# A change to a kernel

A Trainium2 kernel in raw Bass. Each change is traced through the code before it is run; then its result is given, and at the end why.

## The inputs

From the reference program:

~~~python
kernel_name = 'mk_dlrm_tower_d1_rec_r8_dc2d2c'
~~~

The reference program's inputs, by name, type and shape:

~~~text
r_dense: float32 [512, 128]
ids: int32 [512, 26]
tbl_0: float32 [1250, 128]
tbl_1: float32 [125000, 128]
tbl_2: float32 [1250, 128]
tbl_3: float32 [1250, 128]
tbl_4: float32 [1000, 128]
tbl_5: float32 [1250, 128]
tbl_6: float32 [1250, 128]
tbl_7: float32 [1000, 128]
tbl_8: float32 [1000, 128]
tbl_9: float32 [1250, 128]
tbl_10: float32 [1250, 128]
tbl_11: float32 [1000, 128]
tbl_12: float32 [1000, 128]
tbl_13: float32 [12500, 128]
tbl_14: float32 [1250, 128]
tbl_15: float32 [1000, 128]
tbl_16: float32 [1250, 128]
tbl_17: float32 [1250, 128]
tbl_18: float32 [1250, 128]
tbl_19: float32 [12500, 128]
tbl_20: float32 [1000, 128]
tbl_21: float32 [1000, 128]
tbl_22: float32 [1000, 128]
tbl_23: float32 [12500, 128]
tbl_24: float32 [1250, 128]
tbl_25: float32 [1000, 128]
W_top1: float32 [479, 512]
b_top1: float32 [512]
W_top2: float32 [512, 256]
b_top2: float32 [256]
W_top3: float32 [256, 1]
~~~

## The kernel

This version passes the check below.

~~~python
from contextlib import ExitStack
import concourse.bass as bass
from concourse import mybir
VOCABS = [1250, 125000, 1250, 1250, 1000, 1250, 1250, 1000, 1000, 1250, 1250, 1000, 1000, 12500, 1250, 1000,
          1250, 1250, 1250, 12500, 1000, 1000, 1000, 12500, 1250, 1000]
P = 128
B = 512
F = len(VOCABS)
HOT = [4, 7, 8, 11]
GATHERED = [f for f in range(F) if f not in HOT]
NH, NG = len(HOT), len(GATHERED)
V = F + 1
KH = 8
HP = VOCABS[HOT[0]] // KH
HALF = 64
TILE = 2 * HALF
TILES = B // TILE
HALVES = B // HALF
SLOT_HALVES = 4
CHUNKS = HALF * NG // P
PIECES = 4
PS = HALF // PIECES
GROUP = 4
GROUPS = PS // GROUP
QUAD = 32
SLOTS = (F + 3) // 4
H1, H2 = 512, 256
N1, N2 = H1 // P, H2 // P
BANK = 512
def program(nc, table, ids, row_base, dense_t, hot_table, hot_ids, hot_rows, w1_pairs, w1_dense, b1, w2, b2, w3, y):
    f32, f32r, i32, u32 = mybir.dt.float32, mybir.dt.float32r, mybir.dt.int32, mybir.dt.uint32
    ALU = mybir.AluOpType
    ACT = mybir.ActivationFunctionType
    with ExitStack() as ctx:
        def sb(name, shape, dt=f32):
            return ctx.enter_context(nc.sbuf_tensor(name, shape, dt))
        def ps(name, shape):
            return ctx.enter_context(nc.psum_tensor(name, shape, f32))
        def sem(name):
            return ctx.enter_context(nc.semaphore(name))
        ids_sb = sb("ids_sb", [P, HALVES, CHUNKS], i32)
        base_sb = sb("base_sb", [P, CHUNKS], i32)
        rows = sb("rows", [P, SLOT_HALVES, CHUNKS], i32)
        next_rows = sb("next_rows", [P, SLOT_HALVES, CHUNKS], i32)
        gathered = sb("gathered", [P, SLOT_HALVES, CHUNKS, P])
        ident = sb("ident", [P, P])
        hot_sb = sb("hot_sb", [HP, NH, KH, P])
        hot_high = sb("hot_high", [HP, NH, KH, P], f32r)
        hot_low = sb("hot_low", [HP, NH, KH, P], f32r)
        hot_ids_sb = sb("hot_ids_sb", [HP, NH, B], i32)
        hot_rows_sb = sb("hot_rows_sb", [HP, KH])
        onehot = sb("onehot", [HP, 2, KH, B], f32r)
        extra = sb("extra", [P, NH + 1, B])
        vecs = sb("vecs", [P, 2, HALF, QUAD])
        pairs = sb("pairs", [P, SLOTS, TILE])
        w1p_sb = sb("w1p_sb", [P, SLOTS, H1])
        w1d_sb = sb("w1d_sb", [P, H1])
        b1_sb = sb("b1_sb", [P, N1])
        w2_sb = sb("w2_sb", [P, N1, H2])
        b2_sb = sb("b2_sb", [P, N2])
        w3_sb = sb("w3_sb", [P, N2])
        h1_sb = sb("h1_sb", [P, N1, TILE])
        h2_sb = sb("h2_sb", [P, N2, TILE])
        y_sb = sb("y_sb", [1, B])
        turned = ps("turned", [P, PIECES, BANK])
        dots = ps("dots", [P, 2, GROUPS, P])
        spare = ps("spare", [P, 2, BANK])
        h1_ps = [spare[:, 0, 0:TILE], spare[:, 0, TILE:2 * TILE], spare[:, 1, 0:TILE], turned[:, 3, 0:TILE]]
        h2_ps = turned[:, 0:N2, 0:TILE]
        y_ps = turned[0:1, N2, 0:TILE]
        ids_in = sem("ids_in")
        base_in = sem("base_in")
        dense_in = sem("dense_in")
        hot_in = [sem(f"hot_in{f}") for f in range(NH)]
        hot_ids_in = [sem(f"hot_ids_in{f}") for f in range(NH)]
        hot_rows_in = sem("hot_rows_in")
        w1_in = sem("w1_in")
        w2_in = sem("w2_in")
        ident_zero = sem("ident_zero")
        ident_ready = sem("ident_ready")
        half_begun = sem("half_begun")
        rows_ready = sem("rows_ready")
        next_ready = sem("next_ready")
        landed = [sem(f"landed{c}") for c in range(SLOT_HALVES * CHUNKS)]
        ids_ready = sem("ids_ready")
        high_ready = sem("high_ready")
        low_ready = sem("low_ready")
        onehot_ready = sem("onehot_ready")
        found_ready = sem("found_ready")
        found_out = sem("found_out")
        turned_ready = sem("turned_ready")
        vecs_dve = sem("vecs_dve")
        vecs_act = sem("vecs_act")
        extra_cols = sem("extra_cols")
        dots_ready = sem("dots_ready")
        pad_zero = sem("pad_zero")
        pairs_dve = sem("pairs_dve")
        pairs_act = sem("pairs_act")
        h1_low = sem("h1_low")
        h1_mid = sem("h1_mid")
        pairs_free = sem("pairs_free")
        h1_dve = sem("h1_dve")
        h1_act = sem("h1_act")
        h2_sum = sem("h2_sum")
        h2_dve = sem("h2_dve")
        h2_act = sem("h2_act")
        y_sum = sem("y_sum")
        y_ready = sem("y_ready")
        stored = sem("stored")
        def piece_parts(k):
            lo, hi = k * PS * NG, (k + 1) * PS * NG
            whole, some = [], []
            for c in range(lo // P, -(-hi // P)):
                a, b = max(lo - c * P, 0), min(hi - c * P, P)
                if (a, b) == (0, P):
                    whole.append((c, a, b, c * P - lo))
                    continue
                if a == QUAD and b > 2 * QUAD:
                    some.append((c, a, 2 * QUAD, c * P + a - lo))
                    a = 2 * QUAD
                some.append((c, a, b, c * P + a - lo))
            return whole, some
        def evacuate(copy, half, k):
            src = turned[:, k, 0:PS * NG].rearrange("p (s f) -> p s f", f=NG)
            return copy(vecs[:, half, k * PS:(k + 1) * PS, 0:NG], src)
        def spread(copy, half, k, quads):
            for j in quads:
                for q in range(4):
                    n = (F - q + 3) // 4
                    s0 = half * HALF + k * PS + j
                    cols = dots[QUAD * j:QUAD * j + F, k % 2, :, V * j + 1 + q:V * j + 1 + q + 4 * (n - 1) + 1:4]
                    dst = pairs[QUAD * q:QUAD * q + F, 0:n, s0:s0 + PS - GROUP + 1:GROUP]
                    last = copy(dst, cols.rearrange("p g t -> p t g"))
            return last
        block = ctx.enter_context(nc.Block())
        @block.sync
        def _(sp):
            sp.dma_start(ids_sb[:, :, :], ids).then_inc(ids_in, 16)
            for f in range(NH):
                sp.dma_start(hot_sb[:, f, :, :], hot_table[:, f, :, :]).then_inc(hot_in[f], 16)
            sp.dma_start(extra[:, NH, :], dense_t).then_inc(dense_in, 16)
            sp.dma_start(w1p_sb[:, :, :], w1_pairs).then_inc(w1_in, 16)
            sp.dma_start(w1d_sb[:, :], w1_dense).then_inc(w1_in, 16)
            sp.dma_start(w2_sb[:, :, :], w2).then_inc(w2_in, 16)
            sp.wait_ge(next_ready, 1)
            for h in range(SLOT_HALVES):
                sp.wait_ge(turned_ready, PIECES * (h + 1))
                sp.wait_ge(rows_ready, 16 * (h + 1))
                sp.dma_start(rows[:, h, :], next_rows[:, h, :]).then_inc(rows_ready, 16)
            sp.wait_ge(y_ready, TILES)
            sp.dma_start(y, y_sb[:, :]).then_inc(stored, 16)
            sp.wait_ge(stored, 16)
        @block.gpsimd
        def _(pool):
            nc.gpsimd.memset(ident[:, :], 0.0).then_inc(ident_zero, 1)
            pool.wait_ge(ident_zero, 1)
            nc.gpsimd.affine_select(out=ident[:, :], in_=ident[:, :], compare_op=ALU.not_equal, fill=1.0,
                                    base=0, pattern=[[-1, P]], channel_multiplier=1).then_inc(ident_ready, 1)
            nc.gpsimd.memset(vecs[:, :, :, V:QUAD], 0.0).then_inc(pad_zero, 1)
            nc.gpsimd.memset(pairs[:, :, :], 0.0).then_inc(pairs_free, 1)
            with pool.Fori(0, TILES // 2) as u:
                for h in range(SLOT_HALVES):
                    pool.wait_ge(rows_ready, 16 * (h + 1) * u + 16)
                    pool.sem_inc(half_begun, 1)
                    for c in range(CHUNKS):
                        nc.gpsimd.indirect_dma_start(
                            gathered[:, h, c, :], None, table,
                            bass.IndirectOffsetOnAxis(rows[:, h, c:c + 1].bitcast(u32), 0),
                        ).then_inc(landed[h * CHUNKS + c], 16)
        @block.tensor
        def _(pe):
            def transposes(u, v, half, k):
                def one(c, a, b, col):
                    return nc.tensor.transpose(turned[:, k, col:col + b - a], gathered[a:b, 2 * v + half, c, :],
                                               ident[a:b, a:b])
                whole, some = piece_parts(k)
                for part in some[:1] + some[-1:] + whole:
                    pe.wait_ge(landed[(2 * v + half) * CHUNKS + part[0]], 16 * u + 16)
                    if part in whole:
                        one(*part)
                for part in some:
                    last = one(*part)
                last.then_inc(turned_ready, 1)
            def dot_products(t, half, k):
                n = 8 * t + 4 * half + k
                pe.wait_ge((vecs_dve, vecs_act)[k % 2], 4 * t + 2 * half + k // 2 + 1)
                if 4 * half + k >= 2:
                    pe.wait_ge(pairs_dve, n - 1)
                    pe.wait_ge(pairs_act, n - 1)
                for g in range(GROUPS):
                    at = k * PS + g * GROUP
                    group = vecs[:, half, at:at + GROUP, :]
                    last = nc.tensor.matmul(dots[:, k % 2, g, 0:GROUP * V], group.rearrange("p s v -> p (s v)"),
                                            group[:, :, 0:V], start=True, stop=True)
                last.then_inc(dots_ready, 1)
            def one_hot_lookups():
                for f in range(NH):
                    pe.wait_ge(high_ready, f + 1)
                    pe.wait_ge(low_ready, f + 1)
                    if f >= 2:
                        pe.wait_ge(found_out, f - 1)
                    for k in range(KH):
                        pe.wait_ge(onehot_ready, KH * f + k + 1)
                        for part in (hot_high, hot_low):
                            last = nc.tensor.matmul(spare[:, f % 2, :], part[:, f, k, :], onehot[:, f % 2, k, :],
                                                    start=k == 0 and part is hot_high,
                                                    stop=k == KH - 1 and part is hot_low)
                    last.then_inc(found_ready, 1)
            def mlp(t):
                dense = vecs[:, :, :, F].rearrange("p h s -> p (h s)")
                def dense_share(i):
                    nc.tensor.matmul(h1_ps[i], w1d_sb[:, i * P:(i + 1) * P], dense, start=True, stop=False)
                for i in (0, 2, 3):
                    dense_share(i)
                pe.wait_ge(pairs_dve, 8 * t + 8)
                pe.wait_ge(pairs_act, 8 * t + 8)
                for i in range(N1):
                    if i == 1:
                        dense_share(i)
                    for s in range(SLOTS):
                        last = nc.tensor.matmul(h1_ps[i], w1p_sb[:, s, i * P:(i + 1) * P], pairs[:, s, :],
                                                start=False, stop=s == SLOTS - 1)
                    if i:
                        last.then_inc((h1_low, h1_mid, pairs_free)[i - 1], 1)
                for i in range(N1):
                    if i == 0:
                        pe.wait_ge(h1_dve, 2 * t + 1)
                    if i == 2:
                        pe.wait_ge(h1_dve, 2 * t + 2)
                    if i == 3:
                        pe.wait_ge(h1_act, t + 1)
                    for o in range(N2):
                        last = nc.tensor.matmul(h2_ps[:, o, :], w2_sb[:, i, o * P:(o + 1) * P],
                                                h1_sb[:, i, :], start=i == 0, stop=i == N1 - 1)
                        if i == N1 - 1:
                            last.then_inc(h2_sum, 1)
                pe.wait_ge(h2_dve, t + 1)
                pe.wait_ge(h2_act, t + 1)
                for o in range(N2):
                    last = nc.tensor.matmul(y_ps, w3_sb[:, o:o + 1], h2_sb[:, o, :],
                                            start=o == 0, stop=o == N2 - 1)
                last.then_inc(y_sum, 1)
                pe.wait_ge(y_ready, t + 1)
            def half_tile(t, u, v, half):
                transposes(u, v, half, 0)
                for k in range(1, PIECES):
                    late = half == 1 and k == PIECES - 1
                    if not late:
                        transposes(u, v, half, k)
                    if k == 1 and half == 0:
                        pe.wait_ge(extra_cols, t + 1)
                    dot_products(t, half, k - 1)
                    if late:
                        transposes(u, v, half, k)
                dot_products(t, half, PIECES - 1)
            one_hot_lookups()
            pe.wait_ge(ident_ready, 1)
            pe.wait_ge(pad_zero, 1)
            pe.wait_ge(found_out, NH)
            pe.wait_ge(w1_in, 32)
            pe.wait_ge(w2_in, 64)
            with pe.Fori(0, TILES // 2) as u:
                for v in range(2):
                    t = 2 * u + v
                    half_tile(t, u, v, 0)
                    half_tile(t, u, v, 1)
                    mlp(t)
        @block.vector
        def _(dve):
            copy = nc.vector.tensor_copy
            def half_tile(t, half):
                def vectors(k):
                    dve.wait_ge(turned_ready, 8 * t + 4 * half + k + 1)
                    evacuate(copy, half, k).then_inc(vecs_dve, 1)
                def products(k):
                    dve.wait_ge(dots_ready, 8 * t + 4 * half + k + 1)
                    spread(copy, half, k, (0, 1)).then_inc(pairs_dve, 1)
                vectors(0)
                if half == 0:
                    dve.wait_ge(pairs_free, t + 1)
                products(0)
                vectors(2)
                products(1)
                products(2)
                products(PIECES - 1)
            def mlp(t):
                def relu(i):
                    return nc.vector.tensor_scalar(h1_sb[:, i, :], h1_ps[i], b1_sb[:, i:i + 1], 0.0,
                                                   ALU.add, ALU.max)
                dve.wait_ge(h1_low, t + 1)
                relu(0)
                relu(1).then_inc(h1_dve, 1)
                dve.wait_ge(h1_mid, t + 1)
                relu(2).then_inc(h1_dve, 1)
                dve.wait_ge(h2_sum, N2 * t + 1)
                nc.vector.tensor_scalar(h2_sb[:, 0, :], h2_ps[:, 0, :], b2_sb[:, 0:1], 0.0,
                                        ALU.add, ALU.max).then_inc(h2_dve, 1)
                dve.wait_ge(y_sum, t + 1)
                copy(y_sb[0:1, bass.ds(t * TILE, TILE)], y_ps).then_inc(y_ready, 1)
            dve.wait_ge(ids_in, 16)
            dve.wait_ge(base_in, 16)
            base_all = base_sb[:, :].unsqueeze(1).to_broadcast([P, SLOT_HALVES, CHUNKS])
            nc.vector.tensor_tensor(rows[:, :, :], ids_sb[:, 0:SLOT_HALVES, :], base_all,
                                    ALU.add).then_inc(rows_ready, 16)
            nc.vector.tensor_tensor(next_rows[:, :, :], ids_sb[:, SLOT_HALVES:HALVES, :], base_all,
                                    ALU.add).then_inc(next_ready, 1)
            dve.wait_ge(hot_rows_in, 16)
            for f in range(NH):
                dve.wait_ge(high_ready, f + 1)
                nc.vector.tensor_tensor(hot_low[:, f, :, :], hot_sb[:, f, :, :], hot_high[:, f, :, :].bitcast(f32),
                                        ALU.subtract).then_inc(low_ready, 1)
                dve.wait_ge(ids_ready, f + 1)
                if f >= 2:
                    dve.wait_ge(found_ready, f - 1)
                for k in range(KH):
                    nc.vector.tensor_scalar(onehot[:, f % 2, k, :], turned[0:HP, f, :], hot_rows_sb[:, k:k + 1],
                                            None, ALU.is_equal).then_inc(onehot_ready, 1)
            dve.wait_ge(w2_in, 64)
            with dve.Fori(0, TILES // 2) as u:
                for v in range(2):
                    half_tile(2 * u + v, 0)
                    half_tile(2 * u + v, 1)
                    mlp(2 * u + v)
        @block.scalar
        def _(act):
            def copy(dst, src):
                return nc.scalar.activation(dst, src, ACT.Copy)
            act.dma_start(base_sb[:, :], row_base).then_inc(base_in, 16)
            for f in range(NH):
                act.dma_start(hot_ids_sb[:, f, :], hot_ids[f:f + 1, :].to_broadcast([HP, B])
                              ).then_inc(hot_ids_in[f], 16)
                if f == 0:
                    act.dma_start(hot_rows_sb[:, :], hot_rows).then_inc(hot_rows_in, 16)
            act.dma_start(b1_sb[:, :], b1).then_inc(w2_in, 16)
            act.dma_start(b2_sb[:, :], b2).then_inc(w2_in, 16)
            act.dma_start(w3_sb[:, :], w3).then_inc(w2_in, 16)
            def half_tile(t, half):
                def vectors(k):
                    act.wait_ge(turned_ready, 8 * t + 4 * half + k + 1)
                    evacuate(copy, half, k).then_inc(vecs_act, 1)
                def products(k):
                    act.wait_ge(dots_ready, 8 * t + 4 * half + k + 1)
                    spread(copy, half, k, (2, 3)).then_inc(pairs_act, 1)
                if half == 0:
                    act.wait_ge(pairs_free, t + 1)
                    copy(vecs[:, :, :, NG:V].rearrange("p h s v -> p v (h s)"),
                         extra[:, :, bass.ds(t * TILE, TILE)]).then_inc(extra_cols, 1)
                vectors(1)
                products(0)
                products(1)
                vectors(3)
                products(2)
                products(PIECES - 1)
            def mlp(t):
                act.wait_ge(pairs_free, t + 2)
                nc.scalar.activation(h1_sb[:, 3, :], h1_ps[3], ACT.Relu, bias=b1_sb[:, 3:4]).then_inc(h1_act, 1)
                act.wait_ge(h2_sum, N2 * t + 2)
                nc.scalar.activation(h2_sb[:, 1, :], h2_ps[:, 1, :], ACT.Relu,
                                     bias=b2_sb[:, 1:2]).then_inc(h2_act, 1)
            for f in range(NH):
                act.wait_ge(hot_in[f], 16)
                copy(hot_high[:, f, :, :], hot_sb[:, f, :, :]).then_inc(high_ready, 1)
                act.wait_ge(hot_ids_in[f], 16)
                copy(turned[0:HP, f, :], hot_ids_sb[:, f, :]).then_inc(ids_ready, 1)
            for f in range(NH):
                act.wait_ge(found_ready, f + 1)
                copy(extra[:, f, :], spare[:, f % 2, :]).then_inc(found_out, 1)
            act.wait_ge(found_out, NH)
            act.wait_ge(dense_in, 16)
            act.wait_ge(w2_in, 64)
            with act.Fori(0, TILES) as t:
                half_tile(t, 0)
                half_tile(t, 1)
                mlp(t)
def kernel(**inputs):
    import numpy as np
    import concourse.bacc as bacc
    from concourse.bass_utils import run_bass_kernel_spmd
    x = {name: np.asarray(a) for name, a in inputs.items()}
    def chunked(a):
        return np.ascontiguousarray(a.reshape(-1, CHUNKS, P).transpose(2, 0, 1))
    first = np.cumsum([0] + [VOCABS[f] for f in GATHERED[:-1]]).astype(np.int32)
    w1 = x["W_top1"]
    ref_number = [f + 1 for f in GATHERED + HOT] + [0]
    pair_row = {pair: r for r, pair in enumerate(zip(*np.triu_indices(V, k=1)))}
    w1_pairs = np.zeros((P, SLOTS, H1), w1.dtype)
    for m in range(1, V):
        for n in range(m):
            r = pair_row[tuple(sorted((ref_number[n], ref_number[m])))]
            w1_pairs[QUAD * ((m - 1) % 4) + n, (m - 1) // 4] = w1[r]
    n_pairs = V * F // 2
    arrays = {
        "table": np.concatenate([x[f"tbl_{f}"] for f in GATHERED]),
        "ids": chunked(x["ids"][:, GATHERED]),
        "row_base": chunked(np.tile(first, (HALF, 1)))[:, 0, :],
        "dense_t": np.ascontiguousarray(x["r_dense"].T),
        "hot_table": np.ascontiguousarray(
            np.stack([x[f"tbl_{f}"].reshape(HP, KH, P) for f in HOT], axis=1)),
        "hot_ids": np.ascontiguousarray(x["ids"][:, HOT].T),
        "hot_rows": np.arange(HP * KH, dtype=np.float32).reshape(HP, KH),
        "w1_pairs": w1_pairs,
        "w1_dense": np.ascontiguousarray(w1[n_pairs:]),
        "b1": np.ascontiguousarray(x["b_top1"].reshape(N1, P).T),
        "w2": np.ascontiguousarray(x["W_top2"].reshape(N1, P, H2).transpose(1, 0, 2)),
        "b2": np.ascontiguousarray(x["b_top2"].reshape(N2, P).T),
        "w3": np.ascontiguousarray(x["W_top3"].reshape(N2, P).T),
    }
    nc = bacc.Bacc("TRN2", target_bir_lowering=False, num_devices=1)
    aps = [nc.dram_tensor(name, a.shape, mybir.dt.from_np(a.dtype), kind="ExternalInput").ap()
           for name, a in arrays.items()]
    y = nc.dram_tensor("y", (1, B), mybir.dt.float32, kind="ExternalOutput").ap()
    program(nc, *aps, y)
    r = run_bass_kernel_spmd(nc, [arrays], core_ids=[0])
    return r.results[0]["y"].reshape(B, 1)
~~~

## The check

Each version is built for the chip and then run in the instruction-level simulator with its race detector on. The run must end, and the outputs must be finite and agree with the reference within bounds. A version can fail by a data race, a semaphore race, a deadlock, NaN or inf, wrong values, a read of memory that it has not written, or a refusal by the build. The simulator fills memory that was never written with NaN and refuses most reads of bytes that still belong to an earlier tile.

## Change 1, to the kernel above

~~~diff
--- before.py
+++ after.py
@@ -16,7 +16,6 @@
 TILE = 2 * HALF
 TILES = B // TILE
 HALVES = B // HALF
-SLOT_HALVES = 4
 CHUNKS = HALF * NG // P
 PIECES = 4
 PS = HALF // PIECES
@@ -40,9 +39,9 @@
             return ctx.enter_context(nc.semaphore(name))
         ids_sb = sb("ids_sb", [P, HALVES, CHUNKS], i32)
         base_sb = sb("base_sb", [P, CHUNKS], i32)
-        rows = sb("rows", [P, SLOT_HALVES, CHUNKS], i32)
-        next_rows = sb("next_rows", [P, SLOT_HALVES, CHUNKS], i32)
-        gathered = sb("gathered", [P, SLOT_HALVES, CHUNKS, P])
+        all_rows = sb("all_rows", [P, HALVES, CHUNKS], i32)
+        rows = sb("rows", [P, 2, CHUNKS], i32)
+        gathered = sb("gathered", [P, 2, CHUNKS, P])
         ident = sb("ident", [P, P])
         hot_sb = sb("hot_sb", [HP, NH, KH, P])
         hot_high = sb("hot_high", [HP, NH, KH, P], f32r)
@@ -65,9 +64,10 @@
         turned = ps("turned", [P, PIECES, BANK])
         dots = ps("dots", [P, 2, GROUPS, P])
         spare = ps("spare", [P, 2, BANK])
-        h1_ps = [spare[:, 0, 0:TILE], spare[:, 0, TILE:2 * TILE], spare[:, 1, 0:TILE], turned[:, 3, 0:TILE]]
-        h2_ps = turned[:, 0:N2, 0:TILE]
-        y_ps = turned[0:1, N2, 0:TILE]
+        h1_ps = [spare[:, i // 2, i % 2 * TILE:(i % 2 + 1) * TILE] for i in range(N1)]
+        h2_ps = [spare[:, o, 2 * TILE:3 * TILE] for o in range(N2)]
+        y_ps = spare[0:1, 0, 3 * TILE:4 * TILE]
+        hot_ids_ps = [dots[0:HP, i, :, :].rearrange("p g c -> p (g c)") for i in range(2)]
         ids_in = sem("ids_in")
         base_in = sem("base_in")
         dense_in = sem("dense_in")
@@ -79,9 +79,9 @@
         ident_zero = sem("ident_zero")
         ident_ready = sem("ident_ready")
         half_begun = sem("half_begun")
+        rows_found = sem("rows_found")
         rows_ready = sem("rows_ready")
-        next_ready = sem("next_ready")
-        landed = [sem(f"landed{c}") for c in range(SLOT_HALVES * CHUNKS)]
+        landed = [sem(f"landed{c}") for c in range(2 * CHUNKS)]
         ids_ready = sem("ids_ready")
         high_ready = sem("high_ready")
         low_ready = sem("low_ready")
@@ -97,7 +97,6 @@
         pairs_dve = sem("pairs_dve")
         pairs_act = sem("pairs_act")
         h1_low = sem("h1_low")
-        h1_mid = sem("h1_mid")
         pairs_free = sem("pairs_free")
         h1_dve = sem("h1_dve")
         h1_act = sem("h1_act")
@@ -105,7 +104,7 @@
         h2_dve = sem("h2_dve")
         h2_act = sem("h2_act")
         y_sum = sem("y_sum")
-        y_ready = sem("y_ready")
+        y_out = sem("y_out")
         stored = sem("stored")
         def piece_parts(k):
             lo, hi = k * PS * NG, (k + 1) * PS * NG
@@ -120,34 +119,46 @@
                     a = 2 * QUAD
                 some.append((c, a, b, c * P + a - lo))
             return whole, some
-        def evacuate(copy, half, k):
+        def evacuate(copy, m):
+            half, k = divmod(m, PIECES)
             src = turned[:, k, 0:PS * NG].rearrange("p (s f) -> p s f", f=NG)
             return copy(vecs[:, half, k * PS:(k + 1) * PS, 0:NG], src)
-        def spread(copy, half, k, quads):
+        def spread(copy, m, quads):
             for j in quads:
                 for q in range(4):
                     n = (F - q + 3) // 4
-                    s0 = half * HALF + k * PS + j
-                    cols = dots[QUAD * j:QUAD * j + F, k % 2, :, V * j + 1 + q:V * j + 1 + q + 4 * (n - 1) + 1:4]
+                    s0 = m * PS + j
+                    cols = dots[QUAD * j:QUAD * j + F, m % 2, :, V * j + 1 + q:V * j + 1 + q + 4 * (n - 1) + 1:4]
                     dst = pairs[QUAD * q:QUAD * q + F, 0:n, s0:s0 + PS - GROUP + 1:GROUP]
                     last = copy(dst, cols.rearrange("p g t -> p t g"))
             return last
         block = ctx.enter_context(nc.Block())
         @block.sync
         def _(sp):
+            def hot_ids_load(f):
+                sp.dma_start(hot_ids_sb[:, f, :], hot_ids[f:f + 1, :].to_broadcast([HP, B])
+                             ).then_inc(hot_ids_in[f], 16)
             sp.dma_start(ids_sb[:, :, :], ids).then_inc(ids_in, 16)
             for f in range(NH):
                 sp.dma_start(hot_sb[:, f, :, :], hot_table[:, f, :, :]).then_inc(hot_in[f], 16)
+                if f + 1 < NH:
+                    hot_ids_load(f + 1)
             sp.dma_start(extra[:, NH, :], dense_t).then_inc(dense_in, 16)
             sp.dma_start(w1p_sb[:, :, :], w1_pairs).then_inc(w1_in, 16)
             sp.dma_start(w1d_sb[:, :], w1_dense).then_inc(w1_in, 16)
             sp.dma_start(w2_sb[:, :, :], w2).then_inc(w2_in, 16)
-            sp.wait_ge(next_ready, 1)
-            for h in range(SLOT_HALVES):
-                sp.wait_ge(turned_ready, PIECES * (h + 1))
-                sp.wait_ge(rows_ready, 16 * (h + 1))
-                sp.dma_start(rows[:, h, :], next_rows[:, h, :]).then_inc(rows_ready, 16)
-            sp.wait_ge(y_ready, TILES)
+            sp.dma_start(b1_sb[:, :], b1).then_inc(w2_in, 16)
+            sp.dma_start(b2_sb[:, :], b2).then_inc(w2_in, 16)
+            sp.dma_start(w3_sb[:, :], w3).then_inc(w2_in, 16)
+            sp.wait_ge(rows_found, 1)
+            with sp.Fori(0, TILES - 1) as t:
+                for half in range(2):
+                    sp.wait_ge(turned_ready, 8 * t + 4 * half + 4)
+                    sp.wait_ge(rows_ready, 32 * t + 16 * half + 16)
+                    sp.dma_start(rows[:, half, :],
+                                 all_rows[:, bass.ds(2 * t + 2 + half, 1), :].rearrange("p a c -> p (a c)")
+                                 ).then_inc(rows_ready, 16)
+            sp.wait_ge(y_out, TILES + 1)
             sp.dma_start(y, y_sb[:, :]).then_inc(stored, 16)
             sp.wait_ge(stored, 16)
         @block.gpsimd
@@ -158,154 +169,143 @@
                                     base=0, pattern=[[-1, P]], channel_multiplier=1).then_inc(ident_ready, 1)
             nc.gpsimd.memset(vecs[:, :, :, V:QUAD], 0.0).then_inc(pad_zero, 1)
             nc.gpsimd.memset(pairs[:, :, :], 0.0).then_inc(pairs_free, 1)
-            with pool.Fori(0, TILES // 2) as u:
-                for h in range(SLOT_HALVES):
-                    pool.wait_ge(rows_ready, 16 * (h + 1) * u + 16)
+            def gather(half):
+                for c in range(CHUNKS):
+                    nc.gpsimd.indirect_dma_start(
+                        gathered[:, half, c, :], None, table,
+                        bass.IndirectOffsetOnAxis(rows[:, half, c:c + 1].bitcast(u32), 0),
+                    ).then_inc(landed[half * CHUNKS + c], 16)
+            pool.wait_ge(rows_ready, 16)
+            gather(0)
+            gather(1)
+            with pool.Fori(1, TILES) as t:
+                for half in range(2):
+                    pool.wait_ge(rows_ready, 32 * t + 16 * half)
                     pool.sem_inc(half_begun, 1)
-                    for c in range(CHUNKS):
-                        nc.gpsimd.indirect_dma_start(
-                            gathered[:, h, c, :], None, table,
-                            bass.IndirectOffsetOnAxis(rows[:, h, c:c + 1].bitcast(u32), 0),
-                        ).then_inc(landed[h * CHUNKS + c], 16)
+                    gather(half)
         @block.tensor
         def _(pe):
-            def transposes(u, v, half, k):
+            def look_up(f):
+                pe.wait_ge(high_ready, f + 1)
+                pe.wait_ge(low_ready, f + 1)
+                if f >= 2:
+                    pe.wait_ge(found_out, f - 1)
+                for k in range(KH):
+                    pe.wait_ge(onehot_ready, KH * f + k + 1)
+                    for part in (hot_high, hot_low):
+                        last = nc.tensor.matmul(spare[:, f % 2, :], part[:, f, k, :], onehot[:, f % 2, k, :],
+                                                start=k == 0 and part is hot_high,
+                                                stop=k == KH - 1 and part is hot_low)
+                last.then_inc(found_ready, 1)
+            def transposes(t, m):
+                half, k = divmod(m, PIECES)
                 def one(c, a, b, col):
-                    return nc.tensor.transpose(turned[:, k, col:col + b - a], gathered[a:b, 2 * v + half, c, :],
+                    return nc.tensor.transpose(turned[:, k, col:col + b - a], gathered[a:b, half, c, :],
                                                ident[a:b, a:b])
                 whole, some = piece_parts(k)
                 for part in some[:1] + some[-1:] + whole:
-                    pe.wait_ge(landed[(2 * v + half) * CHUNKS + part[0]], 16 * u + 16)
+                    pe.wait_ge(landed[half * CHUNKS + part[0]], 16 * t + 16)
                     if part in whole:
                         one(*part)
                 for part in some:
                     last = one(*part)
                 last.then_inc(turned_ready, 1)
-            def dot_products(t, half, k):
-                n = 8 * t + 4 * half + k
-                pe.wait_ge((vecs_dve, vecs_act)[k % 2], 4 * t + 2 * half + k // 2 + 1)
-                if 4 * half + k >= 2:
-                    pe.wait_ge(pairs_dve, n - 1)
-                    pe.wait_ge(pairs_act, n - 1)
+            def dot_products(t, m):
+                pe.wait_ge((vecs_dve, vecs_act)[m % 2], 4 * t + m // 2 + 1)
+                if m >= 2:
+                    pe.wait_ge(pairs_dve, 8 * t + m - 1)
+                    pe.wait_ge(pairs_act, 8 * t + m - 1)
+                half, k = divmod(m, PIECES)
                 for g in range(GROUPS):
                     at = k * PS + g * GROUP
                     group = vecs[:, half, at:at + GROUP, :]
-                    last = nc.tensor.matmul(dots[:, k % 2, g, 0:GROUP * V], group.rearrange("p s v -> p (s v)"),
+                    last = nc.tensor.matmul(dots[:, m % 2, g, 0:GROUP * V], group.rearrange("p s v -> p (s v)"),
                                             group[:, :, 0:V], start=True, stop=True)
                 last.then_inc(dots_ready, 1)
-            def one_hot_lookups():
-                for f in range(NH):
-                    pe.wait_ge(high_ready, f + 1)
-                    pe.wait_ge(low_ready, f + 1)
-                    if f >= 2:
-                        pe.wait_ge(found_out, f - 1)
-                    for k in range(KH):
-                        pe.wait_ge(onehot_ready, KH * f + k + 1)
-                        for part in (hot_high, hot_low):
-                            last = nc.tensor.matmul(spare[:, f % 2, :], part[:, f, k, :], onehot[:, f % 2, k, :],
-                                                    start=k == 0 and part is hot_high,
-                                                    stop=k == KH - 1 and part is hot_low)
-                    last.then_inc(found_ready, 1)
-            def mlp(t):
-                dense = vecs[:, :, :, F].rearrange("p h s -> p (h s)")
+            def mlp(t, between=lambda m: None):
+                dense = extra[:, NH, bass.ds(t * TILE, TILE)]
                 def dense_share(i):
                     nc.tensor.matmul(h1_ps[i], w1d_sb[:, i * P:(i + 1) * P], dense, start=True, stop=False)
-                for i in (0, 2, 3):
-                    dense_share(i)
+                pe.wait_ge(y_out, t + 1)
+                dense_share(0)
+                dense_share(2)
                 pe.wait_ge(pairs_dve, 8 * t + 8)
                 pe.wait_ge(pairs_act, 8 * t + 8)
                 for i in range(N1):
-                    if i == 1:
+                    if i % 2:
                         dense_share(i)
                     for s in range(SLOTS):
                         last = nc.tensor.matmul(h1_ps[i], w1p_sb[:, s, i * P:(i + 1) * P], pairs[:, s, :],
                                                 start=False, stop=s == SLOTS - 1)
-                    if i:
-                        last.then_inc((h1_low, h1_mid, pairs_free)[i - 1], 1)
-                for i in range(N1):
-                    if i == 0:
-                        pe.wait_ge(h1_dve, 2 * t + 1)
-                    if i == 2:
-                        pe.wait_ge(h1_dve, 2 * t + 2)
-                    if i == 3:
-                        pe.wait_ge(h1_act, t + 1)
-                    for o in range(N2):
-                        last = nc.tensor.matmul(h2_ps[:, o, :], w2_sb[:, i, o * P:(o + 1) * P],
+                    if i % 2:
+                        last.then_inc((h1_low, pairs_free)[i // 2], 1)
+                between(2)
+                pe.wait_ge(h1_dve, t + 1)
+                pe.wait_ge(h1_act, t + 1)
+                for o in range(N2):
+                    for i in range(N1):
+                        last = nc.tensor.matmul(h2_ps[o], w2_sb[:, i, o * P:(o + 1) * P],
                                                 h1_sb[:, i, :], start=i == 0, stop=i == N1 - 1)
-                        if i == N1 - 1:
-                            last.then_inc(h2_sum, 1)
+                    last.then_inc(h2_sum, 1)
+                between(3)
                 pe.wait_ge(h2_dve, t + 1)
                 pe.wait_ge(h2_act, t + 1)
                 for o in range(N2):
                     last = nc.tensor.matmul(y_ps, w3_sb[:, o:o + 1], h2_sb[:, o, :],
                                             start=o == 0, stop=o == N2 - 1)
                 last.then_inc(y_sum, 1)
-                pe.wait_ge(y_ready, t + 1)
-            def half_tile(t, u, v, half):
-                transposes(u, v, half, 0)
-                for k in range(1, PIECES):
-                    late = half == 1 and k == PIECES - 1
-                    if not late:
-                        transposes(u, v, half, k)
-                    if k == 1 and half == 0:
-                        pe.wait_ge(extra_cols, t + 1)
-                    dot_products(t, half, k - 1)
-                    if late:
-                        transposes(u, v, half, k)
-                dot_products(t, half, PIECES - 1)
-            one_hot_lookups()
             pe.wait_ge(ident_ready, 1)
+            look_up(0)
+            look_up(1)
+            for m in range(PIECES):
+                transposes(0, m)
+            look_up(2)
+            look_up(3)
             pe.wait_ge(pad_zero, 1)
             pe.wait_ge(found_out, NH)
             pe.wait_ge(w1_in, 32)
             pe.wait_ge(w2_in, 64)
-            with pe.Fori(0, TILES // 2) as u:
-                for v in range(2):
-                    t = 2 * u + v
-                    half_tile(t, u, v, 0)
-                    half_tile(t, u, v, 1)
-                    mlp(t)
+            with pe.Fori(0, TILES - 1) as t:
+                pe.wait_ge(extra_cols, t + 1)
+                for m in range(2 * PIECES):
+                    if 4 <= m + 2 < 8:
+                        transposes(t, m + 2)
+                    if m + 2 >= 8:
+                        transposes(t + 1, m + 2 - 8)
+                    dot_products(t, m)
+                mlp(t, lambda m: transposes(t + 1, m))
+            t = TILES - 1
+            pe.wait_ge(extra_cols, t + 1)
+            for m in range(2 * PIECES):
+                if 4 <= m + 2 < 7:
+                    transposes(t, m + 2)
+                if m == 6:
+                    transposes(t, 7)
+                dot_products(t, m)
+            mlp(t)
         @block.vector
         def _(dve):
             copy = nc.vector.tensor_copy
-            def half_tile(t, half):
-                def vectors(k):
-                    dve.wait_ge(turned_ready, 8 * t + 4 * half + k + 1)
-                    evacuate(copy, half, k).then_inc(vecs_dve, 1)
-                def products(k):
-                    dve.wait_ge(dots_ready, 8 * t + 4 * half + k + 1)
-                    spread(copy, half, k, (0, 1)).then_inc(pairs_dve, 1)
-                vectors(0)
-                if half == 0:
-                    dve.wait_ge(pairs_free, t + 1)
-                products(0)
-                vectors(2)
-                products(1)
-                products(2)
-                products(PIECES - 1)
-            def mlp(t):
-                def relu(i):
-                    return nc.vector.tensor_scalar(h1_sb[:, i, :], h1_ps[i], b1_sb[:, i:i + 1], 0.0,
+            def vectors(t, m):
+                dve.wait_ge(turned_ready, 8 * t + m + 1)
+                evacuate(copy, m).then_inc(vecs_dve, 1)
+            def products(t, m):
+                dve.wait_ge(dots_ready, 8 * t + m + 1)
+                spread(copy, m, (0, 1)).then_inc(pairs_dve, 1)
+            def mlp(t, last_tile=False):
+                dve.wait_ge(h1_low, t + 1)
+                for i in (0, 1):
+                    last = nc.vector.tensor_scalar(h1_sb[:, i, :], h1_ps[i], b1_sb[:, i:i + 1], 0.0,
                                                    ALU.add, ALU.max)
-                dve.wait_ge(h1_low, t + 1)
-                relu(0)
-                relu(1).then_inc(h1_dve, 1)
-                dve.wait_ge(h1_mid, t + 1)
-                relu(2).then_inc(h1_dve, 1)
+                last.then_inc(h1_dve, 1)
+                if not last_tile:
+                    vectors(t + 1, 2)
                 dve.wait_ge(h2_sum, N2 * t + 1)
-                nc.vector.tensor_scalar(h2_sb[:, 0, :], h2_ps[:, 0, :], b2_sb[:, 0:1], 0.0,
+                nc.vector.tensor_scalar(h2_sb[:, 0, :], h2_ps[0], b2_sb[:, 0:1], 0.0,
                                         ALU.add, ALU.max).then_inc(h2_dve, 1)
                 dve.wait_ge(y_sum, t + 1)
-                copy(y_sb[0:1, bass.ds(t * TILE, TILE)], y_ps).then_inc(y_ready, 1)
-            dve.wait_ge(ids_in, 16)
-            dve.wait_ge(base_in, 16)
-            base_all = base_sb[:, :].unsqueeze(1).to_broadcast([P, SLOT_HALVES, CHUNKS])
-            nc.vector.tensor_tensor(rows[:, :, :], ids_sb[:, 0:SLOT_HALVES, :], base_all,
-                                    ALU.add).then_inc(rows_ready, 16)
-            nc.vector.tensor_tensor(next_rows[:, :, :], ids_sb[:, SLOT_HALVES:HALVES, :], base_all,
-                                    ALU.add).then_inc(next_ready, 1)
-            dve.wait_ge(hot_rows_in, 16)
-            for f in range(NH):
+                copy(y_sb[0:1, bass.ds(t * TILE, TILE)], y_ps).then_inc(y_out, 1)
+            def look_up(f):
                 dve.wait_ge(high_ready, f + 1)
                 nc.vector.tensor_tensor(hot_low[:, f, :, :], hot_sb[:, f, :, :], hot_high[:, f, :, :].bitcast(f32),
                                         ALU.subtract).then_inc(low_ready, 1)
@@ -313,65 +313,118 @@
                 if f >= 2:
                     dve.wait_ge(found_ready, f - 1)
                 for k in range(KH):
-                    nc.vector.tensor_scalar(onehot[:, f % 2, k, :], turned[0:HP, f, :], hot_rows_sb[:, k:k + 1],
+                    nc.vector.tensor_scalar(onehot[:, f % 2, k, :], hot_ids_ps[f % 2], hot_rows_sb[:, k:k + 1],
                                             None, ALU.is_equal).then_inc(onehot_ready, 1)
+            nc.vector.memset(y_sb[:, :], 0.0).then_inc(y_out, 1)
+            dve.wait_ge(ids_in, 16)
+            dve.wait_ge(base_in, 16)
+            base_all = base_sb[:, :].unsqueeze(1).to_broadcast([P, HALVES, CHUNKS])
+            nc.vector.tensor_tensor(rows[:, :, :], ids_sb[:, 0:2, :], base_all[:, 0:2, :],
+                                    ALU.add).then_inc(rows_ready, 16)
+            nc.vector.tensor_tensor(all_rows[:, :, :], ids_sb[:, :, :], base_all, ALU.add).then_inc(rows_found, 1)
+            dve.wait_ge(hot_rows_in, 16)
+            look_up(0)
+            look_up(1)
+            look_up(2)
+            vectors(0, 0)
+            vectors(0, 2)
+            look_up(3)
             dve.wait_ge(w2_in, 64)
-            with dve.Fori(0, TILES // 2) as u:
-                for v in range(2):
-                    half_tile(2 * u + v, 0)
-                    half_tile(2 * u + v, 1)
-                    mlp(2 * u + v)
+            with dve.Fori(0, TILES - 1) as t:
+                dve.wait_ge(pairs_free, t + 1)
+                products(t, 0)
+                products(t, 1)
+                vectors(t, 4)
+                products(t, 2)
+                products(t, 3)
+                vectors(t, 6)
+                products(t, 4)
+                products(t, 5)
+                vectors(t + 1, 0)
+                products(t, 6)
+                products(t, 7)
+                mlp(t)
+            t = TILES - 1
+            dve.wait_ge(pairs_free, t + 1)
+            for m in range(2 * PIECES):
+                products(t, m)
+                if m in (1, 3):
+                    vectors(t, m + 3)
+            mlp(t, last_tile=True)
         @block.scalar
         def _(act):
             def copy(dst, src):
                 return nc.scalar.activation(dst, src, ACT.Copy)
-            act.dma_start(base_sb[:, :], row_base).then_inc(base_in, 16)
-            for f in range(NH):
-                act.dma_start(hot_ids_sb[:, f, :], hot_ids[f:f + 1, :].to_broadcast([HP, B])
-                              ).then_inc(hot_ids_in[f], 16)
-                if f == 0:
-                    act.dma_start(hot_rows_sb[:, :], hot_rows).then_inc(hot_rows_in, 16)
-            act.dma_start(b1_sb[:, :], b1).then_inc(w2_in, 16)
-            act.dma_start(b2_sb[:, :], b2).then_inc(w2_in, 16)
-            act.dma_start(w3_sb[:, :], w3).then_inc(w2_in, 16)
-            def half_tile(t, half):
-                def vectors(k):
-                    act.wait_ge(turned_ready, 8 * t + 4 * half + k + 1)
-                    evacuate(copy, half, k).then_inc(vecs_act, 1)
-                def products(k):
-                    act.wait_ge(dots_ready, 8 * t + 4 * half + k + 1)
-                    spread(copy, half, k, (2, 3)).then_inc(pairs_act, 1)
-                if half == 0:
-                    act.wait_ge(pairs_free, t + 1)
-                    copy(vecs[:, :, :, NG:V].rearrange("p h s v -> p v (h s)"),
-                         extra[:, :, bass.ds(t * TILE, TILE)]).then_inc(extra_cols, 1)
-                vectors(1)
-                products(0)
-                products(1)
-                vectors(3)
-                products(2)
-                products(PIECES - 1)
-            def mlp(t):
+            def vectors(t, m):
+                act.wait_ge(turned_ready, 8 * t + m + 1)
+                evacuate(copy, m).then_inc(vecs_act, 1)
+            def products(t, m):
+                act.wait_ge(dots_ready, 8 * t + m + 1)
+                spread(copy, m, (2, 3)).then_inc(pairs_act, 1)
+            def not_gathered(t):
+                copy(vecs[:, :, :, NG:V].rearrange("p h s v -> p v (h s)"),
+                     extra[:, :, bass.ds(t * TILE, TILE)]).then_inc(extra_cols, 1)
+            def mlp(t, last_tile=False):
                 act.wait_ge(pairs_free, t + 2)
-                nc.scalar.activation(h1_sb[:, 3, :], h1_ps[3], ACT.Relu, bias=b1_sb[:, 3:4]).then_inc(h1_act, 1)
+                for i in (2, 3):
+                    last = nc.scalar.activation(h1_sb[:, i, :], h1_ps[i], ACT.Relu, bias=b1_sb[:, i:i + 1])
+                last.then_inc(h1_act, 1)
                 act.wait_ge(h2_sum, N2 * t + 2)
-                nc.scalar.activation(h2_sb[:, 1, :], h2_ps[:, 1, :], ACT.Relu,
-                                     bias=b2_sb[:, 1:2]).then_inc(h2_act, 1)
-            for f in range(NH):
+                nc.scalar.activation(h2_sb[:, 1, :], h2_ps[1], ACT.Relu, bias=b2_sb[:, 1:2]).then_inc(h2_act, 1)
+                if not last_tile:
+                    vectors(t + 1, 3)
+            def split_table(f):
                 act.wait_ge(hot_in[f], 16)
                 copy(hot_high[:, f, :, :], hot_sb[:, f, :, :]).then_inc(high_ready, 1)
+            def place_ids(f):
                 act.wait_ge(hot_ids_in[f], 16)
-                copy(turned[0:HP, f, :], hot_ids_sb[:, f, :]).then_inc(ids_ready, 1)
-            for f in range(NH):
+                if f >= 2:
+                    act.wait_ge(onehot_ready, KH * (f - 1))
+                copy(hot_ids_ps[f % 2], hot_ids_sb[:, f, :]).then_inc(ids_ready, 1)
+            def keep_found(f):
                 act.wait_ge(found_ready, f + 1)
                 copy(extra[:, f, :], spare[:, f % 2, :]).then_inc(found_out, 1)
+            act.dma_start(base_sb[:, :], row_base).then_inc(base_in, 16)
+            act.dma_start(hot_ids_sb[:, 0, :], hot_ids[0:1, :].to_broadcast([HP, B])).then_inc(hot_ids_in[0], 16)
+            act.dma_start(hot_rows_sb[:, :], hot_rows).then_inc(hot_rows_in, 16)
+            place_ids(0)
+            split_table(0)
+            place_ids(1)
+            split_table(1)
+            split_table(2)
+            split_table(3)
+            keep_found(0)
+            place_ids(2)
+            keep_found(1)
+            place_ids(3)
+            vectors(0, 1)
+            vectors(0, 3)
+            keep_found(2)
+            keep_found(3)
             act.wait_ge(found_out, NH)
             act.wait_ge(dense_in, 16)
+            not_gathered(0)
             act.wait_ge(w2_in, 64)
-            with act.Fori(0, TILES) as t:
-                half_tile(t, 0)
-                half_tile(t, 1)
+            with act.Fori(0, TILES - 1) as t:
+                products(t, 0)
+                products(t, 1)
+                products(t, 2)
+                vectors(t, 5)
+                products(t, 3)
+                products(t, 4)
+                vectors(t, 7)
+                products(t, 5)
+                products(t, 6)
+                vectors(t + 1, 1)
+                products(t, 7)
+                not_gathered(t + 1)
                 mlp(t)
+            t = TILES - 1
+            for m in range(2 * PIECES):
+                products(t, m)
+                if m in (2, 5):
+                    vectors(t, m + 3 if m == 2 else 7)
+            mlp(t, last_tile=True)
 def kernel(**inputs):
     import numpy as np
     import concourse.bacc as bacc
~~~

### Trace

1. The diff in order.
- `SLOT_HALVES` goes. `rows` and `gathered` shrink to 2 halves. `all_rows` [P, 8, 11] replaces `next_rows`.
- PSUM: all of `h1_ps`, `h2_ps`, `y_ps` now sit in `spare`. `hot_ids_ps` aliases the two `dots` banks.
- Semaphores: `rows_found` and `y_out` arrive; `next_ready`, `h1_mid` and `y_ready` go; `landed` has 22.
- `evacuate` and `spread` take m = 0..7.
- SP loads more inputs and refills `rows` in a loop.
- Pool gathers both halves up front, then loops t = 1..3.
- PE transposes two pieces ahead, with tile 0's first four before the loop, and `mlp` transposes between layers.
- DVE and ACT are reordered and their last tile is peeled. ACT's `half_tile`, with `act.wait_ge(pairs_free, t + 1)`, is removed.

2. PSUM size: `turned` 4 banks, `dots` 2 × 4 × 128 fp32 = 2 banks, `spare` 2. That is 8 of 8, as before. `dots[0:HP, i, :, :]` flattened is 512 fp32, equal to B. SBUF shrinks.

3. Can the row refill overtake a gather? `rows_ready` is 16 after DVE. SP t=0: `turned_ready` 4 and `rows_ready` 16, DMA makes 32; then 8 and 32, making 48. t=1 starts at 12 and 48. t=2 ends at 112. Pool waits for 32, 48, 64, 80, 96, 112. PE's `turned_ready` counts 4 before the loop, then 4..7 of tile t, then 0..3 of t+1, so 8t+4 means every chunk of half 0 had landed and been transposed. The waits order both the `rows` and `gathered` overwrites. `all_rows` is indexed 2..7, and SP waits for `rows_found`.

4. Can `turned` be overwritten early? Transpose m=4 (bank 0) comes at loop m=2, after `dot_products(t, 0)` waited `vecs_dve` 4t+1. m=5 follows the wait for piece 1, m=6 that for piece 2, m=7 that for piece 3. `transposes(t + 1, 0)` at m=6 follows the wait for piece 4, and (t+1, 1) that for 5; the two in `mlp` follow those for 6 and 7. The last tile has 4, 5, 6, then 7 at m=6. Each bank has been emptied.

5. Does `vecs` lose a value? DVE's `vectors(t + 1, 0)` follows `products(t, 5)`, so dot product 0 is complete. `not_gathered(t + 1)` follows `products(t, 7)`, hence `dots_ready` 8t+8. The dense product now reads `extra`, so the overwrite no longer touches it, and `extra_cols` orders PE after `dense_in`. Padding is covered by PE's `pad_zero` wait before dot product 0.

6. Does the startup lock? ACT places ids 0 and 1 and splits all tables. DVE computes one-hots 0 and 1; PE looks up 0 and 1, then transposes four pieces. `place_ids(2)` waits `onehot_ready` 8, `place_ids(3)` 16. DVE look-up 2 needs `ids_ready` 3 and `found_ready` 1, both reachable. DVE evacuates 0 and 2, ACT 1 and 3. PE's look-up 2 needs `found_out` 1. All four finish. The id copies and one-hot reads of one bank alternate under waits, and PE enters `dots` only after `found_out` 4.

7. Does the steady loop lock? Dot 4 needs `vecs_dve` 4t+3 and 8t+3 pair counts: DVE gives `vectors(t, 4)` after products 1, then products 2. Dot 5 needs ACT's `vectors(t, 5)`, after products 2. Dots 6 and 7 need `vectors` 6 and 7, after products 3 and 4. The next tile's pieces 0 and 1 are transposed before dots 6 and 7. PE transposes 2 before waiting on `h1_dve`, and 3 before `h2_dve`. Middle and last tiles meet their counts.

8. `spare` in the MLP. Groups 0 and 2 open in different banks; 1 and 3 open only after 0 and 2 close, so a start flag spoils no partial sum. The PSUM page of the Trainium skill says two engines may not touch the same bank and quadrant at once. DVE reads bank 0 after `h1_low` while PE writes bank 1; ACT reads bank 1 after `pairs_free`. `h2_ps` waits for both reads, its two outputs are in separate banks, and `y_ps` waits for `h2_dve` and `h2_act`. The next tile waits `y_out` t+1; the DVE memset supplies the first 1, and SP's final 5 is 1+4. No collision remains.

9. Now the removed wait. `pairs` is first zeroed by `nc.gpsimd.memset(pairs[:, :, :], 0.0).then_inc(pairs_free, 1)`. DVE still waits `pairs_free` 1 before its products. What orders ACT's first `products(0, 0)`? It waits only `dots_ready` 1. Before the loop ACT waits for `found_out`, `dense_in` and `w2_in`, none of them from Pool's memset. For t≥1, ACT's `mlp(t-1)` waited `pairs_free` t+1, which suffices. Tile 0 has no such wait.

10. Does PE pass the order on? It waits `ident_ready` and `pad_zero`; both belong to Pool instructions before the pairs memset. Its first `pairs_dve` wait is at m=2, so it covers ACT's products 2 onward but not 0 and 1. DVE's evacuations before the loop precede its own `pairs_free` wait.

11. Do the gathers pass it on? They are issued by Pool after the memset, and PE waits on `landed`. Between them stands only `pool.wait_ge(rows_ready, 16)`, which is DVE's increment. The GPSIMD page of the Trainium skill states that consecutive Pool instructions are no barrier between Q7 cores: a core moves on while others may still write the earlier output. The DMA page puts descriptor generation on a pair of those cores. These pages therefore do not show that a landed gather proves that all 128 partitions of `pairs` were zeroed. The kernel also puts an explicit `ident_zero` wait between its own two Pool instructions. The semaphores leave the memset and ACT's writes of `pairs[QUAD * q:QUAD * q + F, 0:n, ...]` for j = 2, 3 unordered, on the same bytes.

12. Weighing. Rows, banks, loop counts and startup close. What stays open is tile 0: Pool's zeroing of `pairs` against ACT's products 0 and 1. In time the memset would very probably finish long before, so the values should be right and no NaN is expected; the exposure is to the race detector. The remaining doubt is whether it counts Pool's issue order through the gathers as an order. The forecast is a data race on `pairs`.

Verdict before the run: it fails with a data race (chance of passing: 36 in 100).

### Result

The version failed with a data race.

~~~text
RaceCondition: Single-core race (core 0)
WRITE(pairs) without proper synchronization with prior op WRITE(pairs) which is Pool instruction #9, but this WRITE is only synchronized with Pool instructions through #8.
Prior Instruction I-122 :  PL Memset out=[dt.float32@pairs_set:[[896, 128], [1, 896]]] mode=Const constant=0  update:S[pairs_free]++1
Current Instruction I-1086 : ACT Activation wait:S[dots_ready]>=R[Activation_tmp_1083] out=[dt.float32@pairs_set+2:[[896, 26], [128, 7], [4, 4]]] in=[dt.float32@dots_set+65591:[[1024, 26], [4, 7], [128, 4]], 0, 1, 0] func=ActivationFunctionType.Copy 
  Fil
~~~

## Trying a fix

Step 9 found this: Pool instruction #9 is I-122, the `pairs` memset with `pairs_free` +1; ACT's I-1086, a `products` copy waiting only on `dots_ready`, is synchronized with Pool through #8. ACT needs `pairs_free` 1 before its loop; later tiles have it from `mlp`.

~~~diff
--- before.py
+++ after.py
@@ -406,4 +406,5 @@
             not_gathered(0)
             act.wait_ge(w2_in, 64)
+            act.wait_ge(pairs_free, 1)
             with act.Fori(0, TILES - 1) as t:
                 products(t, 0)
~~~

ACT's tile 0 writes of `pairs` now follow Pool's completed memset. Pool's increment depends on nothing from ACT, so no deadlock arises. PE's next `pairs_free` increment waits for `pairs_act` 8, after this wait, so the count stays safe. Evacuations before `pad_zero` touch other columns of `vecs`. The remaining risk is a fault past the point where the first run stopped, such as in the peeled last tile; its recounted waits and banks close. Chance of passing: 90 in 100.

The patched version passed the check.

The run confirms the repair: with ACT's wait on `pairs_free` the check passes, so no second fault was hidden behind the first. The patch cures the fault in the order of events; the patched version was not run on a chip. It gives up only ACT's freedom to write tile 0's products before the memset completes, and keeps the rest of the change. A `pairs_free` wait on PE beside `pad_zero` would serve too.

## Why change 1 failed

The deciding rule is the checker's: a write needs a synchronized order with another engine's prior write of the same bytes. Before the change, `act.wait_ge(pairs_free, t + 1)` in ACT's `half_tile` gave it. On a chip harm is unclear, but the long start-up makes it unlikely.

The trace in hindsight. The forecast was right. Step 9 decided it, by asking what orders ACT's first `products(0, 0)` after the Pool memset. Steps 10 and 11 hold as well: neither PE's waits nor the landed gathers carry that order. The result settles the doubt left in step 12: the checker does not take Pool's issue order through the gathers as an order. The patched version passed with that one wait added.

To carry over. When a restructured loop drops a per-iteration wait on one engine, check whether its first trip, which writes a buffer that another engine initialises, still has its own or an inherited wait on that initialisation, even if later trips are covered.
